# A change to a kernel

A Trainium2 kernel in raw Bass. Each change is traced through the code before it is run; then its result is given, and at the end why.

## The inputs

From the reference program:

~~~python
kernel_name = 'mk_gps_d1_gnn_r32_90b7ad'
~~~

The reference program's inputs, by name, type and shape:

~~~text
x: float32 [3125, 256]
src: int32 [50000]
dst: int32 [50000]
L0_gnn_W1: float32 [256, 512]
L0_gnn_b1: float32 [512]
L0_gnn_g1: float32 [512]
L0_gnn_bt1: float32 [512]
L0_gnn_W2: float32 [512, 256]
L0_gnn_b2: float32 [256]
L0_gnn_g2: float32 [256]
L0_gnn_bt2: float32 [256]
L0_gnn_eps_gin: float32 []
L0_mix_Wq: float32 [4, 256, 256]
L0_mix_Wk: float32 [4, 256, 256]
L0_mix_Wv: float32 [4, 256, 256]
L0_mix_Wo: float32 [4, 256, 256]
L0_mix_bo: float32 [4, 256]
L0_mix_ln1_g: float32 [4, 256]
L0_mix_ln1_b: float32 [4, 256]
L0_mix_W1: float32 [4, 256, 1024]
L0_mix_b1: float32 [4, 1024]
L0_mix_W2: float32 [4, 1024, 256]
L0_mix_b2: float32 [4, 256]
L0_mix_ln2_g: float32 [4, 256]
L0_mix_ln2_b: float32 [4, 256]
L0_ffn_router_w: float32 [8, 256]
L0_ffn_w1: float32 [8, 256, 256]
L0_ffn_b1: float32 [8, 256]
L0_ffn_w2: float32 [8, 256, 256]
L0_ffn_b2: float32 [8, 256]
~~~

## The kernel

This version passes the check below. Parts that the changes do not touch are left out, as marked.

~~~python
from contextlib import ExitStack
import concourse.bass as bass
from concourse import mybir
F32 = mybir.dt.float32
F16 = mybir.dt.float16
I32 = mybir.dt.int32
U32 = mybir.dt.uint32
ALU = mybir.AluOpType
ACT = mybir.ActivationFunctionType
AX = mybir.AxisListType.X
ds = bass.ds
N, D, L, E = 3125, 256, 4, 8
P = 128
TT = 125
TG = 5
GT = TT * TG
NG = N // GT
NT = N // TT
KC = D // P
FF = 4 * D
FC = FF // P
HEADS, DH = 8, 32
SCALE = DH ** -0.25
# ... lines 24 to 31 left out
GF = 2 * D
GC = GF // P
W_UP = 64.0
K_UP = 256.0
C_DOWN = 1.0 / (W_UP * K_UP)
PARTS = ((0, 375), (375, 250))
# ... lines 38 to 43 left out
def build(nc, a, stop=""):
    ctx = ExitStack()
    with ctx:
        def sb(name, shape, dt):
            return ctx.enter_context(nc.sbuf_tensor(name, shape, dt))
        def sem(name):
            return ctx.enter_context(nc.semaphore(name))
        X = sb("X", [TT, NT * D], F32)
        Z = sb("Z", [TT, (NT + 1) * D], F32)
        ft32 = sb("FT", [P, KC * N], F32)[:, :]
        FT = ft32.bitcast(F16).rearrange("p (s c n) -> p s c n", s=2, c=KC)
        KV = sb("KV", [P, 12800], F32)
        WAs = sb("WAs", [P, 2, WA], F16)
        wb32 = sb("WBs", [P, WB], F32)[:, :]
        hid32 = sb("HID", [P, FC * GT], F32)[:, :]
        WBs = wb32.bitcast(F16).rearrange("p (s n) -> p s n", s=2)
        HID = hid32.bitcast(F16).rearrange("p (s c n) -> p s c n", s=2, c=FC)
        H1 = sb("H1", [TT, TG, D], F32)
        QS = sb("QS", [TT, TG, D], F32)
# ... lines 63 to 70 left out
        IDF = sb("IDF", [P, P], F32)
        MASK = sb("MASK", [P, P], F32)
        EPSB = sb("EPSB", [TT, 2], F32)
# ... lines 74 to 80 left out
        KSUM = sb("KSUM", [P, KC, NG], F32)
# ... lines 82 to 84 left out
        CTX = hid32[:, 4000:4000 + KC * P].bitcast(F16).rearrange("p (s c n) -> p s c n", s=2, c=KC)
        M = sb("M", [P, 2, KC, D], F16)
        KR = KV[:, 0:KC * N].rearrange("p (c n) -> p c n", c=KC)
        V = KV[:TT, KC * N:KC * N + NT * D].bitcast(F16).rearrange("p (s n) -> p s n", s=2)
        KE = hid32[:, 0:KC * GT].rearrange("p (c n) -> p c n", c=KC)
        KT = hid32[:TT, KC * GT:KC * GT + 2 * TG * P].bitcast(F16).rearrange(
            "p (s m j c) -> p s m j c", s=2, m=KC, j=TG)
        XIN = QS
# ... lines 93 to 112 left out
        IOTA = sb("IOTA", [P, TT], F16)
        IDXR = sb("IDXR", [P, RING, 4], I32)
        LOC = sb("LOC", [P, RING, 2], F32)
        OH = sb("OH", [P, RING, 2, TT], F16)
        GAT = KV[:, 0:RING * 2 * D].bitcast(F16).rearrange("p (r c n) -> p r c n", r=RING, c=2)
        GPR = sb("GPR", [P, 3 * GC + 3 * KC], F32)
        GW1 = wb32[:, 0:KC * GF]
        TH = KV[:, 0:GC * N].rearrange("p (c n) -> p c n", c=GC)
        ZT = hid32[:, 0:KC * GT].rearrange("p (c n) -> p c n", c=KC)
# ... lines 122 to 124 left out
        BVE = sb("BVE", [P, 4, GC], F32)
        ID64 = sb("ID64", [TT, TT], F16)
        MWC = 8195
        MWS = MWC // NG
        MW = KV[:, 0:MWC].bitcast(F16).rearrange("p (s n) -> p s n", s=2)
        STM = wb32[:, KC * GF:KC * GF + MWS]
        RW = sb("RW", [P, 2, KC * E], F16)
        RWF = wb32[:, 3600:3600 + 2 * KC * E].rearrange("p (s n) -> p s n", s=2)
        EB1 = sb("EB1", [P, E * KC], F32)
# ... lines 134 to 139 left out
        CB = Z[:, 9 * NT * E:10 * NT * E].rearrange("p (t e) -> p t e", e=E)
        CBG = wb32[:TT, 3560:3560 + TG * E]
        CT = wb32[:E, 2670:2670 + GT]
        XHL = QN[:, :, :].bitcast(F16)
        FFP = ctx.enter_context(nc.psum_tensor("FFP", [P, 4, 512], F32))
        PT = ctx.enter_context(nc.psum_tensor("PT", [P, 2, 512], F32))
        TM = ctx.enter_context(nc.psum_tensor("TM", [P, 2, 512], F32))
        KTP = [b.rearrange("p b c -> p (b c)")[:TT, :TG * P].rearrange("p (j c) -> p j c", j=TG)
# ... lines 148 to 162 left out
        UX, U1, U2, U3 = Unit("x"), Unit("1"), Unit("2"), Unit("3")
        names = """list_step bn_step x_loaded x_used xn_hl_hi xn_hl_lo xn_stored z_init consts consts0 prm0_loaded prm_loaded wa_loaded wa_used wa_split wb_loaded wb_used wb_split k_mm k_evac k_max v_hi q_max qv_mm qv_evac q_exp q_sum q_rinv q_norm q_turned q_hi q_lo kmax_all k_bias ke ke_turned kt_hi kt_lo ctx_zero ctx_mm ctx_acc ctx_lo m_mm m_lo ao_mm ao_evac f1_mm g_hi g_lo f2_mm f2_evac eps_ready out_stored xhl_free held dst_loaded cnt cnt_mm g_list list_ready consts1 bias_step oh_loc oh_done agg_mm agg_add gw_loaded zs z_turned zt t_mm t_evac t_stat bn_mv bn_b xhl_loaded xhl_used th_relu th_hi th_lo y_mm y_evac y_stat r_relu r_turned x1 x_in_loaded x_in_used x_plus mw_loaded mw_used mw_split rw_lo x_tok log_mm log rt comb cbg cb_turned ct cb_mm cb_add e1_mm eg_hi eg_lo e2_mm e_out""".split()
        S = {n: sem(n) for n in names}
# ... lines 166 to 168 left out
        def hold(engine, semaphore, value):
            engine.wait_ge(semaphore, value)
            engine.sem_inc(S["held"], 1)
        def xt(t):
            return X[:, ds(t * D, D)]
        def ft(part, k, off, w):
            return FT[:, part, k, ds(off, w)]
        @block.sync
        def _(sp):
# ... lines 178 to 192 left out
            def store_xn(g):
                sp.wait_ge(S["xn_hl_lo"], g + 1)
                sp.dma_start(a["xn_hl"].rearrange("(g j p) d -> g p j d", g=NG, j=TG)[ds(g, 1)]
                             .rearrange("a p j d -> p (a j) d"), XHL).then_inc(S["xn_stored"], 16)
                sp.wait_ge(S["xn_stored"], 16 * g + 16)
                sp.sem_inc(S["xhl_free"], 1)
# ... lines 199 to 213 left out
            with sp.Fori(0, L) as l:
                sp.wait_ge(U1.lo, 15 * l + 13)
# ... lines 216 to 226 left out
                with sp.Fori(0, NG - 1) as g:
                    next_wa(l, g)
                    edges_of(l * NG + g + 1)
                next_wa(l, NG - 1)
            sp.wait_ge(S["f2_evac"], L * NG * TG + 1)
            sp.dma_start(GW1, a["gw1"]).then_inc(S["gw_loaded"], 16)
            sp.dma_start(GPR[:, :], a["gprm"]).then_inc(S["gw_loaded"], 16)
            sp.dma_start(RWF[:, 0, :], a["rw"]).then_inc(S["gw_loaded"], 16)
# ... lines 235 to 247 stand in the diff
                sp.wait_ge(S["e_out"], g * (E * TG) + E * TG + 1)
                sp.dma_start(a["out"].rearrange("(g j p) d -> g p j d", g=NG, j=TG)[ds(g, 1)].rearrange("a p j d -> p (a j) d"),
# ... lines 250 to 261 stand in the diff
            pool.sem_inc(S["wb_used"], 1)
            pool.sem_inc(S["q_norm"], 1)
            pool.sem_inc(S["x_tok"], 1)
            pool.memset(EXPO[:, :], -0.5).then_inc(S["consts0"], 1)
            pool.memset(IDF[:, :], 0.0).then_inc(S["consts0"], 1)
            pool.memset(MASK[:, :], 1.0).then_inc(S["consts0"], 1)
            pool.memset(SELF, W_UP).then_inc(S["consts0"], 1)
            pool.iota(KIDI[:, :], pattern=[[P, 2]], base=0, channel_multiplier=1).then_inc(S["consts0"], 1)
            pool.iota(IOTI, pattern=[[1, TT]], base=0, channel_multiplier=0).then_inc(S["consts0"], 1)
            pool.iota(R8I[:, :], pattern=[[-1, E]], base=E, channel_multiplier=0).then_inc(S["consts0"], 1)
# ... lines 272 to 277 left out
            pool.affine_select(out=SELF, in_=SELF, compare_op=ALU.is_ge, fill=0.0, base=0,
                               pattern=[[-2, L], [0, TT]], channel_multiplier=1).then_inc(S["consts0"], 1)
            pool.wait_ge(S["consts0"], 10)
            pool.affine_select(out=SELF, in_=SELF, compare_op=ALU.is_ge, fill=0.0, base=1,
                               pattern=[[2, L], [0, TT]], channel_multiplier=-1).then_inc(S["consts1"], 1)
            hold(pool, S["consts1"], 1)
# ... lines 284 to 289 left out
            pool.memset(Z[:, NT * D:(NT + 1) * D], 0.0).then_inc(S["consts"], 1)
            pool.memset(ONES, 1.0).then_inc(S["consts"], 1)
            pool.memset(CNT[:, 0:1], 0.0).then_inc(S["consts"], 1)
            pool.memset(CNT[:, NT:NT + 1], float(ER)).then_inc(S["consts"], 1)
            pool.tensor_scalar(ID64[:, :], IDF[:TT, :TT], W_UP, 0.0, ALU.mult, ALU.add).then_inc(S["consts"], 1)
            def rstd(U, u):
                hold(pool, U.moments, (u + 1) * TG)
                pool.tensor_scalar(U.VE[:, :], U.MV[:, :, 1], 1.0, EPS, ALU.mult, ALU.add).then_inc(U.scales, 1)
                pool.wait_ge(U.scales, 3 * u + 1)
                pool.tensor_tensor(U.RS[:, :], U.VE[:, :], EXPO[:TT, 0:TG], ALU.pow).then_inc(U.scales, 1)
                pool.wait_ge(U.scales, 3 * u + 2)
                pool.tensor_tensor(U.MR[:, :], U.MV[:, :, 0], U.RS[:, :], ALU.mult).then_inc(U.scales, 1)
            def split_a(i, g):
                hold(pool, S["wa_split"], 3 * i + 1)
                pool.tensor_scalar(STA[:, :], STA[:, :], W_UP, 0.0, ALU.mult, ALU.add).then_inc(S["wa_split"], 1)
# ... lines 305 to 333 left out
            hold(pool, S["xn_stored"], 16 * NG)
            with pool.Fori(0, L) as l:
                with pool.Fori(0, NG) as g:
                    n = l * NG + g
                    pool.wait_ge(S["q_turned"], n * 3 + 1)
                    for j in range(TG):
                        pool.wait_ge(S["q_rinv"], n * TG + j + 1)
                        pool.tensor_tensor(QN[:, j, :].rearrange("p (h c) -> p h c", h=HEADS),
                                           QS[:, j, :].rearrange("p (h c) -> p h c", h=HEADS),
                                           RINV[:, j, :].unsqueeze(2).to_broadcast([TT, HEADS, DH]), ALU.mult)\
                            .then_inc(S["q_norm"], 1)
                    split_b(n, g)
                hold(pool, S["ke"], (l + 1) * NG * KC)
                gathers(l * NG, range(0, 6))
                rstd(U2, l * NG)
                gathers(l * NG, range(6, RING))
                with pool.Fori(0, NG - 1) as g:
                    n = l * NG + g
                    gathers(n + 1, range(0, 9))
                    rstd(U2, n + 1)
                    gathers(n + 1, range(9, RING))
                    rstd(U1, n + NG)
                    split_a(n + NG, g)
                split_a(l * NG + 2 * NG - 1, NG - 1)
                rstd(U1, l * NG + 2 * NG - 1)
            def bn_scales(i, chunks, g0, b0):
                pool.wait_ge(S["bn_mv"], (GC, GC + KC)[i])
                pool.tensor_scalar(BVE[:, 0, :chunks], BMV[:, :chunks, 1], 1.0, EPS, ALU.mult, ALU.add).then_inc(S["bn_step"], 1)
                pool.wait_ge(S["bn_step"], 4 * i + 1)
                pool.tensor_tensor(BVE[:, 1, :chunks], BVE[:, 0, :chunks], EXPO[:, :chunks], ALU.pow).then_inc(S["bn_step"], 1)
                pool.wait_ge(S["bn_step"], 4 * i + 2)
                pool.tensor_tensor(BVE[:, 2, :chunks], BVE[:, 1, :chunks], GPR[:, g0:g0 + chunks], ALU.mult).then_inc(S["bn_step"], 1)
                pool.wait_ge(S["bn_step"], 4 * i + 3)
                pool.tensor_tensor(BVE[:, 0, :chunks], BVE[:, 2, :chunks], BMV[:, :chunks, 0], ALU.mult).then_inc(S["bn_step"], 1)
                pool.wait_ge(S["bn_step"], 4 * i + 4)
                pool.tensor_tensor(BVE[:, 3, :chunks], GPR[:, b0:b0 + chunks], BVE[:, 0, :chunks], ALU.subtract).then_inc(S["bn_b"], 1)
            pool.wait_ge(S["gw_loaded"], 80)
            pool.tensor_scalar(RWF[:, 1, :], RWF[:, 0, :], W_UP, 0.0, ALU.mult, ALU.add).then_inc(S["rw_lo"], 1)
            pool.wait_ge(S["rw_lo"], 1)
# ... lines 373 to 402 stand in the diff
            pe.sem_inc(S["ke_turned"], 2)
            pe.sem_inc(S["ctx_mm"], 2)
            for c in ("y_mm", "cb_mm"):
                pe.sem_inc(S[c], 1)
            pe.sem_inc(S["r_turned"], 1)
            pe.sem_inc(S["z_turned"], 1)
            pe.sem_inc(S["agg_mm"], RING)
            for U in (U1, U2, U3):
                pe.sem_inc(U.turned, 1)
            def turn(U, u, H, free, pairs=(0, 1, 2)):
                for i in pairs:
# ... lines 414 to 417 left out
                    for t in range(w // TT):
                        for c in range(KC):
                            last = pe.transpose(PT[:, i % 2, c * 250 + t * TT:c * 250 + (t + 1) * TT],
                                                H[:, 2 * i + t, c * P:(c + 1) * P], IDF[:TT, :TT])
                    last.then_inc(U.turned, 1)
            def mm3(out, lhs, rhs, chunks, more=False):
                for k in range(chunks):
                    for s, (x, y) in enumerate(PASSES):
                        last = pe.matmul(out, lhs(x, k), rhs(y, k), start=(k == 0 and s == 0),
                                         stop=(not more and k == chunks - 1 and s == len(PASSES) - 1))
                return last
            pe.wait_ge(S["consts"], 10)
            pe.wait_ge(S["cnt"], NT - 1)
            pe.matmul(TM[:, 0, 0:NT + 1], ONES[:TT], CNT[:, :], start=True, stop=True).then_inc(S["cnt_mm"], 1)
            pe.wait_ge(S["g_list"], 6)
            pe.matmul(TM[:, 1, :], ONES, DIAG.rearrange("p w h n -> p (w h n)"), start=True, stop=True).then_inc(S["cnt_mm"], 1)
            pe.wait_ge(S["list_ready"], 3)
            with pe.Fori(0, NG - 1) as g:
                turn(U1, g, H1, {0: (U1.lo, g * 3 + 1), 2: (U1.lo, g * 3 + 2)})
            def bias(out, l, w):
                return pe.matmul(out, SEL[:, ds(l, 1), :].rearrange("p a c -> p (a c)"), BIAS[:, w * D:(w + 1) * D],
                                 start=False, stop=True)
            def k_product(l, g, n):
                pe.wait_ge(U1.lo, 3 * n + 4)
                pe.wait_ge(S["k_evac"], 4 * n + 1)
                for m in range(KC):
                    for p, (off, w) in enumerate(PARTS):
# ... lines 445 to 453 left out
            def turn_q(n, pairs=(0, 1, 2)):
                for i in pairs:
# ... lines 456 to 459 left out
                    for t in range(w // TT):
                        for c in range(KC):
                            last = pe.transpose(PT[:, i % 2, c * 250 + t * TT:c * 250 + (t + 1) * TT],
# ... lines 463 to 476 left out
            def aggregate(n, u, free):
                pe.wait_ge(S["oh_done"], n * RING + 2 * u + 2)
                pe.wait_ge(*free)
                for h in range(2):
                    r = 2 * u + h
                    pe.wait_ge(gathered[u], 64 * n + 64)
                    for c in range(2):
                        for s in range(2):
                            last = pe.matmul(TM[:TT, u % 2, h * D:(h + 1) * D], OH[:, r, c, :], GAT[:, r, c, s * D:(s + 1) * D],
# ... lines 486 to 528 left out
            with pe.Fori(0, L) as l:
# ... lines 530 to 546 left out
                def turn_k(g, m):
# ... lines 548 to 550 left out
                    for j in range(TG):
                        last = pe.transpose(KTP[m][:, j, :], KE[:, m, j * TT:(j + 1) * TT], IDF[:, :])
                    last.then_inc(S["ke_turned"], 1)
                def context(g, m):
# ... lines 555 to 557 left out
                    for j in range(TG):
                        for s, (x, y) in enumerate(PASSES):
                            last = pe.matmul(TM[:, m, :P], V[:, x, ds(g * (TG * D) + (j * D + m * P), P)],
# ... lines 561 to 575 left out
                for m in range(KC):
                    for s, (x, y) in enumerate(PASSES):
                        last = pe.matmul(FFP[:, 0, m * D:(m + 1) * D], CTX[:, x, m, :],
# ... lines 579 to 592 left out
            with pe.Fori(0, NG) as g:
                for i, (off, w) in enumerate(PAIRS):
                    pe.wait_ge(S["zs"], g + 1)
                    pe.wait_ge(S["zt"], 3 * g + 1 + (1 if i == 2 else 0))
                    for t in range(w // TT):
                        for c in range(KC):
                            last = pe.transpose(PT[:, i % 2, c * 250 + t * TT:c * 250 + (t + 1) * TT],
                                                H1[:, 2 * i + t, c * P:(c + 1) * P], IDF[:TT, :TT])
                    last.then_inc(S["z_turned"], 1)
                pe.wait_ge(S["zt"], 3 * g + 4)
                for m in range(GC):
                    for p, (off, w) in enumerate(PARTS):
                        pe.wait_ge(S["t_evac"], 8 * g + 2 * m + p + 1)
                        for k in range(KC):
                            last = pe.matmul(FFP[:, 2 * (m % 2) + p, :w], GW1[:, k * GF + m * P:k * GF + (m + 1) * P],
                                             ZT[:, k, off:off + w], start=(k == 0), stop=(k == KC - 1))
                        last.then_inc(S["t_mm"], 1)
            pe.wait_ge(S["wa_split"], 3 * (L + 1) * NG)
            with pe.Fori(0, NG) as g:
                pe.wait_ge(S["th_lo"], g * GC + GC)
                pe.wait_ge(S["xhl_loaded"], 16 * g + 16)
                for m in range(KC):
                    for p, (off, w) in enumerate(PARTS):
                        pe.wait_ge(S["y_evac"], 4 * g + 2 * m + p + 1)
                        out = FFP[:, 2 * m + p, :w]
                        for k in range(GC):
                            for s, (x, y) in enumerate(PASSES):
                                pe.matmul(out, WAs[:, x, k * D + m * P:k * D + (m + 1) * P], HID[:, y, k, off:off + w],
                                          start=(k == 0 and s == 0), stop=False, skip_group_check=True)
                        tiles = range(off // TT, (off + w) // TT)
                        for j in tiles:
                            for s in range(2):
                                last = pe.matmul(FFP[:, 2 * m + p, j * TT - off:(j + 1) * TT - off],
                                                 XHL[:, j, s * D + m * P:s * D + (m + 1) * P], ID64[:, :],
                                                 start=False, stop=(j == tiles[-1] and s == 1), skip_group_check=True)
                        last.then_inc(S["y_mm"], 1)
            with pe.Fori(0, NG) as g:
                pe.wait_ge(S["r_relu"], KC * (g + 1))
                for j in range(TG):
                    if j != 1:
                        pe.wait_ge(S["x1"], g * TG + (j if j else 1))
                    for c in range(KC):
                        last = pe.transpose(TM[:TT, j % 2, c * P:(c + 1) * P], ZT[:, c, j * TT:(j + 1) * TT], IDF[:, :])
                    last.then_inc(S["r_turned"], 1)
            pe.wait_ge(S["rw_lo"], 3)
            with pe.Fori(0, NG) as g:
                turn(U3, g, H1, {0: (U3.lo, 3 * g + 1), 2: (U3.lo, 3 * g + 2)})
                pe.wait_ge(U3.lo, 3 * g + 4)
                pe.wait_ge(S["log"], g + 1)
                for j in range(TG):
# ... lines 643 to 680 stand in the diff
            def split_hi(stage, loaded, W, w, split, i, g):
                act.wait_ge(loaded, 16 * i + 16)
                act.activation(W[:, 0, ds(g * w, w)], stage[:, :], ACT.Copy, scale=W_UP).then_inc(split, 1)
            def split_hi_a(i, g):
                split_hi(STA, S["wa_loaded"], WAs, WAS, S["wa_split"], i, g)
            def ln_hi(U, u, g, scale, bias, pairs=(0, 1, 2)):
                for i in pairs:
                    off, w = PAIRS[i]
                    act.wait_ge(U.turned, 3 * u + i + 2)
                    for c in range(KC):
                        ps = PT[:, i % 2, c * 250:c * 250 + w]
                        act.activation(ft(0, c, g * GT + off, w), ps, ACT.Identity,
                                       bias=bias[:, c:c + 1], scale=scale[:, c:c + 1]).then_inc(U.hi, 1)
                        act.activation(ps, ps, ACT.Identity,
                                       bias=bias[:, c:c + 1], scale=scale[:, c:c + 1]).then_inc(U.hi, 1)
            act.wait_ge(S["prm0_loaded"], 48)
            act.activation(EPSB[:, 1:2], EPSB[:, 0:1], ACT.Identity, bias=1.0, scale=1.0).then_inc(S["eps_ready"], 1)
            act.wait_ge(S["eps_ready"], 1)
            def rows_of_xn(g):
                for j in range(TG):
# ... lines 701 to 703 left out
                    act.activation(XHL[:, j, 0:D], xt(g * TG + j), ACT.Copy).then_inc(S["xn_hl_hi"], 1)
                    act.activation(Z[:, ds(g * (TG * D) + j * D, D)], xt(g * TG + j), ACT.Copy,
                                   scale=EPSB[:, 1:2]).then_inc(S["z_init"], 1)
            rows_of_xn(0)
            split_hi_a(0, 0)
            with act.Fori(1, NG) as g:
                rows_of_xn(g)
                split_hi_a(g, g)
                ln_hi(U1, g - 1, g - 1, PR0[:, 0:KC], PR0[:, KC:2 * KC])
            def q_hi(g, n, pairs=(0, 1, 2)):
                for i in pairs:
                    off, w = PAIRS[i]
                    act.wait_ge(S["q_turned"], 3 * n + i + 2)
                    act.activation(FT[:, 0, :, ds(g * GT + off, w)],
                                   PT[:, i % 2, 0:500].rearrange("p (c w) -> p c w", c=KC)[:, :, :w],
                                   ACT.Copy, scale=W_UP).then_inc(S["q_hi"], 1)
            def phase_a(l, g, n, with_q, with_ln=False):
                for m in range(KC):
                    for p, (off, w) in enumerate(PARTS):
# ... lines 723 to 744 left out
            def gelu(n):
                for m in range(FC):
                    for p, (off, w) in enumerate(PARTS):
                        ps = FFP[:, 2 * (m % 2) + p, :w]
                        act.wait_ge(S["f1_mm"], 16 * n + 2 * m + p + 1)
                        act.activation(HID[:, 0, m, off:off + w], ps, ACT.Gelu, bias=PRM[:, 8 + m:9 + m],
                                       scale=1 / W_UP).then_inc(S["g_hi"], 1)
                        act.activation(ps, ps, ACT.Gelu, bias=PRM[:, 8 + m:9 + m],
                                       scale=1 / W_UP).then_inc(S["g_hi"], 1)
            with act.Fori(0, L) as l:
# ... lines 755 to 759 left out
                def k_exp(g, m):
                    act.wait_ge(S["ke_turned"], (l * NG + g) * KC + m + 1)
                    act.activation(KE[:, m, :], KR[:, m, ds(g * GT, GT)], ACT.Exp, bias=NKB[:, m:m + 1],
                                   scale=SCALE / W_UP, accum_out=KSUM[:, m, ds(g, 1)]).then_inc(S["ke"], 1)
# ... lines 764 to 782 left out
                hold(act, S["m_mm"], l + 1)
# ... lines 784 to 787 left out
                with act.Fori(1, NG - 1) as g:
                    n = l * NG + g
                    gelu(n)
                    ln_hi(U1, n + NG - 1, g - 1, PRM[:, 0:2], PRM[:, 2:4])
# ... lines 792 to 794 left out
                ln_hi(U1, n0 + 2 * NG - 2, NG - 2, PRM[:, 0:2], PRM[:, 2:4])
                split_hi_a(n0 + 2 * NG - 1, NG - 1)
            act.sem_inc(S["zt"], 1)
            act.sem_inc(S["t_evac"], 4)
            act.sem_inc(S["y_evac"], 4)
            act.sem_inc(S["ct"], 1)
            act.wait_ge(S["gw_loaded"], 80)
            with act.Fori(0, NG) as g:
                for i, (off, w) in enumerate(PAIRS):
                    act.wait_ge(S["z_turned"], 3 * g + i + 2)
                    act.activation(ZT[:, :, off:off + w],
                                   PT[:, i % 2, 0:500].rearrange("p (c w) -> p c w", c=KC)[:, :, :w],
                                   ACT.Copy).then_inc(S["zt"], 1)
                for m in range(GC):
                    for p, (off, w) in enumerate(PARTS):
                        act.wait_ge(S["t_mm"], 8 * g + 2 * m + p + 1)
                        act.activation(TH[:, m, ds(g * GT + off, w)], FFP[:, 2 * (m % 2) + p, :w], ACT.Identity,
                                       bias=GPR[:, m:m + 1]).then_inc(S["t_evac"], 1)
            act.wait_ge(S["bn_b"], 1)
            with act.Fori(0, NG) as g:
                for m in range(GC):
                    act.activation(TH[:, m, ds(g * GT, GT)], TH[:, m, ds(g * GT, GT)], ACT.Relu,
                                   bias=BVE[:, 3, m:m + 1], scale=BVE[:, 2, m:m + 1]).then_inc(S["th_relu"], 1)
                hold(act, S["y_mm"], 4 * g + 1)
                for m in range(GC):
                    hold(act, S["th_relu"], g * GC + m + 1)
                    act.activation(HID[:, 0, m, :], TH[:, m, ds(g * GT, GT)], ACT.Copy).then_inc(S["th_hi"], 1)
                for m in range(KC):
                    for p, (off, w) in enumerate(PARTS):
                        act.wait_ge(S["y_mm"], 4 * g + 2 * m + p + 2)
# ... lines 825 to 835 stand in the diff
                    act.activation(FT[:, 0, :, ds(g * GT + off, w)],
                                   PT[:, i % 2, 0:500].rearrange("p (c w) -> p c w", c=KC)[:, :, :w],
# ... lines 838 to 860 stand in the diff
                         ("f2_evac", 1), ("g_lo", 1)):
                v.sem_inc(S[s], c)
            v.sem_inc(U1.lo, 1)
            v.sem_inc(U2.lo, 1)
            v.sem_inc(U3.lo, 1)
            v.sem_inc(S["oh_loc"], RING)
            v.sem_inc(S["agg_add"], 1)
            for c in ("x1", "log", "cb_add", "e_out"):
                v.sem_inc(S[c], 1)
            v.sem_inc(S["eg_lo"], 4)
            def stats(U, u, src):
                for j in range(TG):
                    v.bn_stats(U.ST[:, j, :], src(j)).then_inc(U.stats, 1)
                hold(v, U.stats, u * TG + TG)
                for j in range(TG):
                    v.bn_aggr(U.MV[:, j, :], U.ST[:, j, :]).then_inc(U.moments, 1)
            def norm(U, u, src, dst):
                v.wait_ge(U.scales, 3 * u + 3)
                for j in range(TG):
                    v.tensor_scalar(dst(j), src(j), U.RS[:, j:j + 1], U.MR[:, j:j + 1], ALU.mult,
                                    ALU.subtract).then_inc(U.h, 1)
            def ln_lo(U, u, g, pairs=(0, 1, 2)):
                for i in pairs:
                    off, w = PAIRS[i]
                    v.wait_ge(U.hi, 12 * u + 4 * (i + 1))
                    v.tensor_tensor(FT[:, 1, :, ds(g * GT + off, w)],
                                    PT[:, i % 2, 0:500].rearrange("p (c w) -> p c w", c=KC)[:, :, :w],
                                    FT[:, 0, :, ds(g * GT + off, w)], ALU.subtract).then_inc(U.lo, 1)
            tile_of = lambda g: lambda j: X[:, ds(g * (TG * D) + j * D, D)]
            def first_norms(g, before, after):
                norm(UX, g, tile_of(g), tile_of(g))
                if after:
                    hold(v, S["x_loaded"], 16 * g + 32)
                    stats(UX, g + 1, tile_of(g + 1))
                if before:
                    v.wait_ge(U1.turned, 3 * (g - 1) + 1)
                    norm(U1, g - 1, tile_of(g - 1), lambda j: H1[:, j, :])
                hold(v, UX.h, (g + 1) * TG)
                stats(U1, g, tile_of(g))
                for j in range(TG):
                    v.wait_ge(S["xn_hl_hi"], g * TG + j + 1)
                    last = v.tensor_tensor(XHL[:, j, D:2 * D], tile_of(g)(j), XHL[:, j, 0:D], ALU.subtract)
                last.then_inc(S["xn_hl_lo"], 1)
                if before:
                    ln_lo(U1, g - 1, g - 1)
            hold(v, S["x_loaded"], 16)
            stats(UX, 0, tile_of(0))
# ... lines 908 to 911 left out
            for t in range(1, NT):
                v.tensor_scalar(JUNK[:, t, :], DSTF, float(t * TT), 0.0, ALU.is_lt, ALU.add,
# ... lines 914 to 975 left out
            def one_hot(n, u):
# ... lines 977 to 981 left out
                for r in (2 * u, 2 * u + 1):
                    v.wait_ge(S["oh_loc"], (n + 1) * RING + r + 1)
                    for c in range(2):
                        last = v.tensor_scalar(OH[:, r, c, :], IOTA[:, :], LOC[:, r, c:c + 1], None, ALU.is_equal)
# ... lines 986 to 1054 left out
                st1 = lambda j: tile_stats(U1, n + NG, g, S["f2_evac"], n, j)
# ... lines 1056 to 1104 left out
            with v.Fori(0, L) as l:
# ... lines 1106 to 1169 left out
                normalise(U1, n4 + NG, NG - 1, H1)
            v.wait_ge(U1.h, (L + 1) * NT)
            hold(v, S["agg_add"], L * NG * RING + 1)
            with v.Fori(0, NG) as g:
                v.wait_ge(S["z_turned"], 3 * g + 1)
                v.tensor_copy(H1[:, :, :], Z[:, ds(g * (TG * D), TG * D)].rearrange("p (j d) -> p j d", j=TG)).then_inc(S["zs"], 1)
                for m in range(GC):
                    for p, (off, w) in enumerate(PARTS):
                        hold(v, S["t_evac"], 8 * g + 2 * m + p + 5)
                        v.bn_stats(BST[:, m, ds(g * 12 + p * 6, 6)], TH[:, m, ds(g * GT + off, w)]).then_inc(S["t_stat"], 1)
            v.wait_ge(S["t_stat"], NG * GC * 2)
            for m in range(GC):
                v.bn_aggr(BMV[:, m, :], BST[:, m, :]).then_inc(S["bn_mv"], 1)
            hold(v, S["bn_b"], 1)
            v.sem_inc(S["xhl_used"], 1)
            with v.Fori(0, NG) as g:
                for m in range(GC):
                    v.wait_ge(S["th_hi"], g * GC + m + 1)
                    v.tensor_tensor(HID[:, 1, m, :], TH[:, m, ds(g * GT, GT)], HID[:, 0, m, :], ALU.subtract)\
                        .then_inc(S["th_lo"], 1)
                for m in range(KC):
                    for p, (off, w) in enumerate(PARTS):
                        hold(v, S["y_evac"], 4 * g + 2 * m + p + 5)
                        v.bn_stats(BST[:, m, ds(g * 12 + p * 6, 6)], Y[:, m, ds(g * GT + off, w)]).then_inc(S["y_stat"], 1)
                v.sem_inc(S["xhl_used"], 1)
            v.wait_ge(S["y_stat"], NG * KC * 2)
            for m in range(KC):
                v.bn_aggr(BMV[:, m, :], BST[:, m, :]).then_inc(S["bn_mv"], 1)
            hold(v, S["bn_mv"], GC + KC)
            with v.Fori(0, NG) as g:
                for j in range(TG):
                    x = X[:, ds(g * (TG * D) + j * D, D)]
                    if j == 0:
# ... lines 1203 to 1215 stand in the diff
                                    PT[:, i % 2, 0:500].rearrange("p (c w) -> p c w", c=KC)[:, :, :w],
                                    FT[:, 0, :, ds(g * GT + off, w)], ALU.subtract).then_inc(U3.lo, 1)
# ... lines 1218 to 1223 stand in the diff
            v.wait_ge(S["log"], NG + 1)
            v.tensor_reduce(RM[:, 0, :], LG[:, :, :], AX, ALU.max).then_inc(S["rt"], 1)
            v.wait_ge(S["rt"], 1)
            v.tensor_tensor(wide(0), LG[:, :, :], per(0), ALU.subtract).then_inc(S["rt"], 1)
            v.wait_ge(S["rt"], 3)
            v.tensor_reduce(RM[:, 1, :], wide(1), AX, ALU.add).then_inc(S["rt"], 1)
            v.wait_ge(S["rt"], 4)
            v.reciprocal(RM[:, 2, :], RM[:, 1, :]).then_inc(S["rt"], 1)
            v.wait_ge(S["rt"], 5)
            v.tensor_tensor(wide(2), wide(1), per(2), ALU.mult).then_inc(S["rt"], 1)
            n = 6
            src = 2
            for k in range(2):
# ... lines 1237 to 1241 left out
                v.tensor_tensor(wide(4), wide(3), r8, ALU.mult).then_inc(S["rt"], 1)
# ... lines 1243 to 1247 left out
                if k == 0:
                    v.wait_ge(S["rt"], n)
                    v.scalar_tensor_tensor(wide(7), wide(5), -2.0, wide(2), ALU.mult, ALU.add).then_inc(S["rt"], 1)
# ... lines 1251 to 1253 left out
            v.tensor_tensor(RM[:, 0, :], RM[:, 3, :], RM[:, 4, :], ALU.add).then_inc(S["rt"], 1)
            v.tensor_tensor(wide(0), wide(5), wide(6), ALU.add).then_inc(S["rt"], 1)
            v.wait_ge(S["rt"], n + 2)
            v.tensor_scalar(RM[:, 1, :], RM[:, 0, :], 1e-12, None, ALU.max).then_inc(S["rt"], 1)
            v.tensor_tensor(wide(1), wide(0), wide(2), ALU.mult).then_inc(S["rt"], 1)
            v.wait_ge(S["rt"], n + 4)
            v.reciprocal(RM[:, 2, :], RM[:, 1, :]).then_inc(S["rt"], 1)
            v.wait_ge(S["rt"], n + 5)
            v.tensor_tensor(wide(3), wide(1), per(2), ALU.mult).then_inc(S["rt"], 1)
# ... lines 1263 to 1296 stand in the diff
    import concourse.bacc as bacc
    from concourse.bass_utils import run_bass_kernel_spmd
    i = {k: np.asarray(v) for k, v in inputs.items()}
    def cols(w):
        w = w.reshape(*w.shape[:-2], w.shape[-2] // P, P, w.shape[-1])
        w = np.moveaxis(w, -3, -2)
        return w.reshape(*w.shape[:-2], -1)
    def pad(w, n):
# ... lines 1305 to 1314 left out
    data = {
# ... lines 1316 to 1318 left out
        "bias": np.repeat(np.concatenate([i["L0_mix_bo"], i["L0_mix_b2"]], -1), 2, axis=0),
        "eps": i["L0_gnn_eps_gin"].reshape(1, 1),
        "wa": wa.reshape(L + 1, P, NG, WAS),
        "wb": wb.reshape(L, P, NG, WBS),
# ... lines 1323 to 1341 left out
~~~

## The check

Each version is built for the chip and then run in the instruction-level simulator with its race detector on. The run must end, and the outputs must be finite and agree with the reference within bounds. A version can fail by a data race, a semaphore race, a deadlock, NaN or inf, wrong values, a read of memory that it has not written, or a refusal by the build. The simulator fills memory that was never written with NaN and refuses most reads of bytes that still belong to an earlier tile.

## Change 1, to the kernel above

~~~diff
--- before.py
+++ after.py
@@ -235,13 +235,14 @@
             sp.dma_start(EB1[:, :], a["eb1"]).then_inc(S["gw_loaded"], 16)
             sp.dma_start(EB2, a["eb2"]).then_inc(S["gw_loaded"], 16)
             with sp.Fori(0, NG) as g:
+                sp.wait_ge(S["x_in_used"], g + 1)
+                sp.dma_start(XIN[:, :, :], a["x"].rearrange("(g j p) d -> g p j d", g=NG, j=TG)[ds(g, 1)]
+                             .rearrange("a p j d -> p (a j) d")).then_inc(S["x_in_loaded"], 16)
+            with sp.Fori(0, NG) as g:
                 sp.wait_ge(S["xhl_used"], g + 1)
                 sp.dma_start(XHL, a["xn_hl"].rearrange("(g j p) d -> g p j d", g=NG, j=TG)[ds(g, 1)]
                              .rearrange("a p j d -> p (a j) d")).then_inc(S["xhl_loaded"], 16)
             with sp.Fori(0, NG) as g:
-                sp.wait_ge(S["x_in_used"], g + 1)
-                sp.dma_start(XIN[:, :, :], a["x"].rearrange("(g j p) d -> g p j d", g=NG, j=TG)[ds(g, 1)]
-                             .rearrange("a p j d -> p (a j) d")).then_inc(S["x_in_loaded"], 16)
                 sp.wait_ge(S["mw_used"], g + 1)
                 sp.dma_start(STM, a["mw"][:, ds(g, 1), :].rearrange("p a c -> p (a c)")).then_inc(S["mw_loaded"], 16)
             with sp.Fori(0, NG) as g:
@@ -250,12 +251,6 @@
                              X[:, ds(g * (TG * D), TG * D)].rearrange("p (j d) -> p j d", j=TG))\
                     .then_inc(S["out_stored"], 16)
             sp.wait_ge(S["out_stored"], 16 * NG)
-            if stop == "mix":
-                sp.wait_ge(S["f2_evac"], L * NG * TG + 1)
-                sp.wait_ge(S["xn_stored"], 16 * NG)
-                sp.dma_start(a["out"].rearrange("(t p) d -> p t d", t=NT), X[:, :].rearrange("p (t d) -> p t d", t=NT))\
-                    .then_inc(S["out_stored"], 16)
-                sp.wait_ge(S["out_stored"], 16)
         @block.gpsimd
         def _(pool):
             pool.sem_inc(S["wa_used"], 1)
@@ -373,30 +368,25 @@
             pool.tensor_copy(RW[:, 0, :], RWF[:, 1, :]).then_inc(S["rw_lo"], 1)
             pool.wait_ge(S["rw_lo"], 2)
             pool.tensor_tensor(RW[:, 1, :], RWF[:, 1, :], RW[:, 0, :], ALU.subtract).then_inc(S["rw_lo"], 1)
-            bn_scales(0, GC, GC, 2 * GC)
-            bn_scales(1, KC, 3 * GC + KC, 3 * GC + 2 * KC)
+            hold(pool, S["f2_evac"], L * NG * TG + 1)
             pool.sem_inc(S["x_in_used"], 1)
-            pool.sem_inc(S["mw_used"], 1)
             with pool.Fori(0, NG) as g:
                 xg = X[:, ds(g * TG * D, TG * D)].rearrange("p (j d) -> p j d", j=TG)
                 pool.wait_ge(S["x_in_loaded"], 16 * g + 16)
                 pool.tensor_tensor(xg, xg, XIN[:, :, :], ALU.add).then_inc(S["x_plus"], 1)
                 hold(pool, S["x_plus"], g + 1)
                 pool.sem_inc(S["x_in_used"], 1)
-                hold(pool, S["mw_loaded"], 16 * g + 16)
-                pool.tensor_scalar(STM, STM, W_UP, 0.0, ALU.mult, ALU.add).then_inc(S["mw_split"], 1)
-                hold(pool, S["mw_split"], 3 * g + 1)
-                pool.tensor_copy(MW[:, 0, ds(g * MWS, MWS)], STM).then_inc(S["mw_split"], 1)
-                pool.wait_ge(S["mw_split"], 3 * g + 2)
-                pool.tensor_tensor(MW[:, 1, ds(g * MWS, MWS)], STM, MW[:, 0, ds(g * MWS, MWS)],
-                                   ALU.subtract).then_inc(S["mw_split"], 1)
-                hold(pool, S["mw_split"], 3 * g + 3)
-                pool.sem_inc(S["mw_used"], 1)
-            with pool.Fori(0, NG) as g:
-                rstd(U3, g)
+            bn_scales(0, GC, GC, 2 * GC)
+            bn_scales(1, KC, 3 * GC + KC, 3 * GC + 2 * KC)
+            rstd(U3, 0)
+            def add_tokens(g):
                 xg = X[:, ds(g * TG * D, TG * D)].rearrange("p (j d) -> p j d", j=TG)
                 pool.wait_ge(U3.h, (g + 1) * TG)
                 pool.tensor_tensor(xg, xg, H1[:, :, :], ALU.add).then_inc(S["x_tok"], 1)
+            with pool.Fori(0, NG - 1) as g:
+                add_tokens(g)
+                rstd(U3, g + 1)
+            add_tokens(NG - 1)
         @block.tensor
         def _(pe):
             pe.sem_inc(S["q_turned"], 1)
@@ -643,38 +633,61 @@
                     last = mm3(TM[:TT, 0, j * E:(j + 1) * E], lambda x, k: ft(x, k, g * GT + j * TT, TT),
                                lambda y, k: RW[:, y, k * E:(k + 1) * E], KC)
                 last.then_inc(S["log_mm"], 1)
-            with pe.Fori(0, NG) as g:
+            def turn_combine(g):
                 pe.wait_ge(S["cbg"], g + 1)
                 pe.wait_ge(S["ct"], 2 * g + 1)
                 for j in range(TG):
                     last = pe.transpose(PT[:E, j // 4, (j % 4) * TT:(j % 4 + 1) * TT], CBG[:, j * E:(j + 1) * E], IDF[:TT, :TT])
                 last.then_inc(S["cb_turned"], 1)
+            def combine_b2(g):
                 pe.wait_ge(S["ct"], 2 * g + 3)
                 for j in range(TG):
-                    if j != 1:
-                        pe.wait_ge(S["cb_add"], g * TG + (j if j else 1))
+                    if j == 0:
+                        pe.wait_ge(S["e_out"], g * (E * TG) + 1)
+                    if j > 1:
+                        pe.wait_ge(S["cb_add"], g * TG + j)
                     pe.matmul(TM[:TT, j % 2, :D], CT[:, j * TT:(j + 1) * TT], EB2, start=True, stop=True)\
                         .then_inc(S["cb_mm"], 1)
-            pe.wait_ge(S["mw_split"], 3 * NG)
-            pe.wait_ge(S["cb_add"], NT + 1)
-            with pe.Fori(0, NG) as g:
-                with pe.Fori(0, E // 2) as h:
-                    for q in range(2):
-                        e, x = h * 2 + q, g * E + h * 2 + q
-                        for m in range(KC):
-                            pe.wait_ge(S["eg_lo"], 4 * x + 2 * m + 2)
-                            for p, (off, w) in enumerate(PARTS):
-                                mm3(FFP[:, 2 * m + p, :w],
-                                    lambda s, k: MW[:, s, ds(e * (4 * D) + (k * D + m * P), P)],
-                                    lambda s, k: ft(s, k, g * GT + off, w), KC).then_inc(S["e1_mm"], 1)
-                    for q in range(2):
-                        e, x = h * 2 + q, g * E + h * 2 + q
+                pe.wait_ge(S["cb_add"], (g + 1) * TG + 1)
+            def e1(g, e, m):
+                pe.wait_ge(S["eg_lo"], 4 * (g * E + e) + 2 * m + 2)
+                for p, (off, w) in enumerate(PARTS):
+                    mm3(FFP[:, 2 * m + p, :w],
+                        lambda s, k: MW[:, s, ds(e * (4 * D) + (k * D + m * P), P)],
+                        lambda s, k: ft(s, k, g * GT + off, w), KC).then_inc(S["e1_mm"], 1)
+            def e2(g, e, q, tiles):
+                x = g * E + e
+                for j in tiles:
+                    if j == 0:
                         pe.wait_ge(S["eg_lo"], 4 * x + 4 + 4)
-                        for j in range(TG):
-                            if j != 1:
-                                pe.wait_ge(S["e_out"], x * TG + (j if j else 1))
-                            mm3(TM[:TT, j % 2, :D], lambda s, k: HID[:, s, 2 * q + k, j * TT:(j + 1) * TT],
-                                lambda s, k: MW[:, s, ds(e * (4 * D) + (2 * D + k * D), D)], KC).then_inc(S["e2_mm"], 1)
+                    if j != 1:
+                        pe.wait_ge(S["e_out"], x * TG + (j if j else 1))
+                    mm3(TM[:TT, j % 2, :D], lambda s, k: HID[:, s, 2 * q + k, j * TT:(j + 1) * TT],
+                        lambda s, k: MW[:, s, ds(e * (4 * D) + (2 * D + k * D), D)], KC).then_inc(S["e2_mm"], 1)
+            def expert_step(g, e, q, following):
+                if following:
+                    e1(*following, 0)
+                e2(g, e, q, (0, 1))
+                if following:
+                    e1(*following, 1)
+                e2(g, e, q, (2, 3, 4))
+            def expert_group(g, last):
+                combine_b2(g)
+                with pe.Fori(0, E // 2 - 1) as h:
+                    expert_step(g, h * 2, 0, (g, h * 2 + 1))
+                    expert_step(g, h * 2 + 1, 1, (g, h * 2 + 2))
+                if not last:
+                    turn_combine(g + 1)
+                expert_step(g, E - 2, 0, (g, E - 1))
+                expert_step(g, E - 1, 1, None if last else (g + 1, 0))
+            pe.wait_ge(S["mw_used"], NG + 1)
+            pe.wait_ge(S["log"], NG + 1)
+            e1(0, 0, 0)
+            e1(0, 0, 1)
+            turn_combine(0)
+            with pe.Fori(0, NG - 1) as g:
+                expert_group(g, False)
+            expert_group(NG - 1, True)
         @block.scalar
         def _(act):
             act.sem_inc(S["k_evac"], 1)
@@ -825,11 +838,14 @@
                         act.activation(Y[:, m, ds(g * GT + off, w)], FFP[:, 2 * m + p, :w], ACT.Identity,
                                        bias=GPR[:, 3 * GC + m:3 * GC + m + 1], scale=1 / W_UP).then_inc(S["y_evac"], 1)
             act.wait_ge(S["bn_b"], 2)
+            hold(act, S["th_lo"], NG * GC)
             with act.Fori(0, NG) as g:
                 act.wait_ge(S["r_turned"], g * TG + 1)
                 for c in range(KC):
                     act.activation(ZT[:, c, :], Y[:, c, ds(g * GT, GT)], ACT.Relu, bias=BVE[:, 3, c:c + 1],
                                    scale=BVE[:, 2, c:c + 1]).then_inc(S["r_relu"], 1)
+                hold(act, S["mw_loaded"], 16 * g + 16)
+                act.activation(MW[:, 0, ds(g * MWS, MWS)], STM, ACT.Copy, scale=W_UP).then_inc(S["mw_split"], 1)
             with act.Fori(0, NG) as g:
                 for i, (off, w) in enumerate(PAIRS):
                     act.wait_ge(U3.turned, 3 * g + i + 2)
@@ -838,23 +854,35 @@
                                    ACT.Copy).then_inc(U3.hi, 1)
             act.wait_ge(S["rt"], 2)
             act.activation(RT[:, 1, :, :], RT[:, 0, :, :], ACT.Exp).then_inc(S["rt"], 1)
-            with act.Fori(0, NG) as g:
+            def combine_up(g):
                 act.wait_ge(S["cb_turned"], g + 1)
                 act.wait_ge(S["cb_mm"], g * TG + 1)
                 act.activation(CT[:, 0:4 * TT], PT[:E, 0, 0:4 * TT], ACT.Copy).then_inc(S["ct"], 1)
                 act.activation(CT[:, 4 * TT:GT], PT[:E, 1, 0:TT], ACT.Copy).then_inc(S["ct"], 1)
-            with act.Fori(0, NG) as g:
-                with act.Fori(0, E // 2) as h:
-                    for q in range(2):
-                        e, x = h * 2 + q, g * E + h * 2 + q
-                        for m in range(KC):
-                            for p, (off, w) in enumerate(PARTS):
-                                ps = FFP[:, 2 * m + p, :w]
-                                hold(act, S["e1_mm"], 4 * x + 2 * m + p + 1)
-                                act.activation(HID[:, 0, 2 * q + m, off:off + w], ps, ACT.Gelu,
-                                               bias=EB1[:, ds(e * KC + m, 1)], scale=1 / W_UP).then_inc(S["eg_hi"], 1)
-                                act.activation(ps, ps, ACT.Gelu, bias=EB1[:, ds(e * KC + m, 1)],
-                                               scale=1 / W_UP).then_inc(S["eg_hi"], 1)
+            def expert_gelu(g, e, q):
+                x = g * E + e
+                for m in range(KC):
+                    for p, (off, w) in enumerate(PARTS):
+                        ps = FFP[:, 2 * m + p, :w]
+                        hold(act, S["e1_mm"], 4 * x + 2 * m + p + 1)
+                        act.activation(HID[:, 0, 2 * q + m, off:off + w], ps, ACT.Gelu,
+                                       bias=EB1[:, ds(e * KC + m, 1)], scale=1 / W_UP).then_inc(S["eg_hi"], 1)
+                        act.activation(ps, ps, ACT.Gelu, bias=EB1[:, ds(e * KC + m, 1)],
+                                       scale=1 / W_UP).then_inc(S["eg_hi"], 1)
+            def expert_group(g, last):
+                with act.Fori(0, E // 2 - 1) as h:
+                    expert_gelu(g, h * 2 + 1, 1)
+                    expert_gelu(g, h * 2 + 2, 0)
+                if not last:
+                    combine_up(g + 1)
+                expert_gelu(g, E - 1, 1)
+                if not last:
+                    expert_gelu(g + 1, 0, 0)
+            expert_gelu(0, 0, 0)
+            combine_up(0)
+            with act.Fori(0, NG - 1) as g:
+                expert_group(g, False)
+            expert_group(NG - 1, True)
         @block.vector
         def _(v):
             for s, c in (("x_used", 1), ("qv_evac", 1), ("q_lo", 1), ("kt_lo", 2), ("ctx_acc", 2), ("ao_evac", 1),
@@ -1203,13 +1231,16 @@
                         v.wait_ge(S["x_plus"], g + 1)
                     v.wait_ge(S["r_turned"], g * TG + j + 2)
                     v.tensor_tensor(x, TM[:TT, j % 2, :D], x, ALU.add).then_inc(S["x1"], 1)
+                v.wait_ge(S["mw_split"], g + 1)
+                v.scalar_tensor_tensor(MW[:, 1, ds(g * MWS, MWS)], STM, W_UP, MW[:, 0, ds(g * MWS, MWS)], ALU.mult,
+                                       ALU.subtract).then_inc(S["mw_used"], 1)
             hold(v, S["x1"], NT + 1)
-            with v.Fori(0, NG) as g:
-                tile = lambda j: X[:, ds(g * (TG * D) + j * D, D)]
-                stats(U3, g, tile)
+            def last_norm(g, after):
                 v.wait_ge(U3.turned, 3 * g + 1)
                 v.wait_ge(S["x_tok"], g + 1)
-                norm(U3, g, tile, lambda j: H1[:, j, :])
+                norm(U3, g, tile_of(g), lambda j: H1[:, j, :])
+                if after:
+                    stats(U3, g + 1, tile_of(g + 1))
                 for i, (off, w) in enumerate(PAIRS):
                     v.wait_ge(U3.hi, 3 * g + i + 1)
                     v.tensor_tensor(FT[:, 1, :, ds(g * GT + off, w)],
@@ -1218,6 +1249,10 @@
                 v.wait_ge(S["log_mm"], g + 1)
                 v.tensor_scalar(LG[:, ds(g * TG, TG), :].rearrange("p t e -> p (t e)"), TM[:TT, 0, 0:TG * E], 1 / W_UP, None,
                                 ALU.mult).then_inc(S["log"], 1)
+            stats(U3, 0, tile_of(0))
+            with v.Fori(0, NG - 1) as g:
+                last_norm(g, True)
+            last_norm(NG - 1, False)
             wide = lambda k: RT[:, k, :, :]
             per = lambda k: RM[:, k, :].unsqueeze(2).to_broadcast([TT, NT, E])
             r8 = R8[:, :].unsqueeze(1).to_broadcast([TT, NT, E])
@@ -1263,34 +1298,55 @@
             v.wait_ge(S["rt"], n + 6)
             v.tensor_scalar(CB[:, :, :], wide(3), 1 / W_UP, None, ALU.mult).then_inc(S["comb"], 1)
             hold(v, S["comb"], 1)
-            with v.Fori(0, NG) as g:
+            def combine_tile(g):
                 v.wait_ge(S["ct"], 2 * g + 1)
                 v.tensor_copy(CBG, RT[:, 3, ds(g * TG, TG), :].rearrange("p t e -> p (t e)")).then_inc(S["cbg"], 1)
+            def expert_lo(g, e, q, m, p):
+                off, w = PARTS[p]
+                v.wait_ge(S["eg_hi"], 8 * (g * E + e) + 4 * m + 2 * p + 2)
+                v.tensor_tensor(HID[:, 1, 2 * q + m, off:off + w], FFP[:, 2 * m + p, :w],
+                                HID[:, 0, 2 * q + m, off:off + w], ALU.subtract).then_inc(S["eg_lo"], 1)
+            def expert_out(g, e, j):
+                x = g * E + e
+                xt_ = X[:, ds(g * (TG * D) + j * D, D)]
+                v.wait_ge(S["e2_mm"], x * TG + j + 1)
+                v.wait_ge(S["e_out"], x * TG + 1)
+                v.scalar_tensor_tensor(xt_, TM[:TT, j % 2, :D],
+                                       CB[:, :, :].rearrange("p t e -> p (t e)")[:, ds(g * (TG * E) + e + j * E, 1)],
+                                       xt_, ALU.mult, ALU.add).then_inc(S["e_out"], 1)
+            def expert_step(g, e, following, q):
+                lo = lambda m, p: expert_lo(*following, q, m, p) if following else None
+                lo(0, 0)
+                expert_out(g, e, 0)
+                lo(0, 1)
+                expert_out(g, e, 1)
+                lo(1, 0)
+                expert_out(g, e, 2)
+                lo(1, 1)
+                expert_out(g, e, 3)
+                expert_out(g, e, 4)
+            def expert_group(g, last):
                 for j in range(TG):
                     x = X[:, ds(g * (TG * D) + j * D, D)]
                     if j == 0:
                         v.wait_ge(S["x_tok"], g + 2)
                     v.wait_ge(S["cb_mm"], g * TG + j + 2)
                     v.tensor_tensor(x, TM[:TT, j % 2, :D], x, ALU.add).then_inc(S["cb_add"], 1)
-            hold(v, S["cb_add"], NT + 1)
-            with v.Fori(0, NG) as g:
-                with v.Fori(0, E // 2) as h:
-                    for q in range(2):
-                        x = g * E + h * 2 + q
-                        for m in range(KC):
-                            for p, (off, w) in enumerate(PARTS):
-                                v.wait_ge(S["eg_hi"], 8 * x + 4 * m + 2 * p + 2)
-                                v.tensor_tensor(HID[:, 1, 2 * q + m, off:off + w], FFP[:, 2 * m + p, :w],
-                                                HID[:, 0, 2 * q + m, off:off + w], ALU.subtract).then_inc(S["eg_lo"], 1)
-                    for q in range(2):
-                        e, x = h * 2 + q, g * E + h * 2 + q
-                        for j in range(TG):
-                            xt_ = X[:, ds(g * (TG * D) + j * D, D)]
-                            v.wait_ge(S["e2_mm"], x * TG + j + 1)
-                            v.wait_ge(S["e_out"], x * TG + 1)
-                            v.scalar_tensor_tensor(xt_, TM[:TT, j % 2, :D],
-                                                   CB[:, :, :].rearrange("p t e -> p (t e)")[:, ds(g * (TG * E) + e + j * E, 1)],
-                                                   xt_, ALU.mult, ALU.add).then_inc(S["e_out"], 1)
+                hold(v, S["cb_add"], (g + 1) * TG + 1)
+                with v.Fori(0, E // 2 - 1) as h:
+                    expert_step(g, h * 2, (g, h * 2 + 1), 1)
+                    expert_step(g, h * 2 + 1, (g, h * 2 + 2), 0)
+                if not last:
+                    combine_tile(g + 1)
+                expert_step(g, E - 2, (g, E - 1), 1)
+                expert_step(g, E - 1, None if last else (g + 1, 0), 0)
+            combine_tile(0)
+            for m in range(KC):
+                for p in range(2):
+                    expert_lo(0, 0, 0, m, p)
+            with v.Fori(0, NG - 1) as g:
+                expert_group(g, False)
+            expert_group(NG - 1, True)
 _SHAPES = {}
 def kernel(**inputs):
     import numpy as np
~~~

### Trace

1. Hunks in order.
 - Sync: the `x_in` loads into XIN (= QS) move to their own loop before the `xhl` loads. The `mw` loads into STM stay in a loop that waits on `mw_used`. The `stop == "mix"` block goes.
 - Pool: `hold` on `f2_evac` and the adds X += XIN now come before `bn_scales`. The line `pool.sem_inc(S["mw_used"], 1)` and the whole MW split are removed. The `rstd(U3)` and token-add loop is skewed by one group.
 - PE: combine transposes (PT), b2 products (TM), and e1 (FFP) and e2 (TM) products are interleaved. The gate `mw_split >= 3*NG` becomes `mw_used >= NG + 1`.
 - ACT: `hold` on `th_lo`, then MW hi is written from STM inside the r_relu loop. The expert gelu is pipelined.
 - DVE: MW lo by `scalar_tensor_tensor`, incrementing `mw_used`. The U3 stats are skewed. The CBG copy, b2 adds, expert lo and expert out are interleaved.

2. Sync, first loop. `x_in_used >= g + 1`: Pool gives the credit after `hold(pool, S["f2_evac"], L * NG * TG + 1)`, 101 with L=4, NG=5, TG=5. DVE's preset 1 plus 100 evacuations reach it. Pool reaches this line after `gw_loaded >= 80`, five DMAs of 16 which Sync issues before the loop. g=0 needs 1, g=2 needs 3, g=4 needs 5; Pool adds one per group. The loop finishes and Sync goes on to the `xhl` loads.

3. Is X free when Pool adds? The f2 evacuations are complete, and the earlier `rstd(U1, ...)` waited for the last moments. The last `normalise(U1, n4 + NG, NG - 1, H1)` follows those scales. If it reads X of group 4, nothing printed orders that read before Pool's add at g=4: Pool does not wait for `U1.h`, and formerly `bn_mv` gave that order through DVE. The body of `normalise` is left out, so its source is not shown. This stays a possible race resting on an unseen line.

4. The `xhl` loads: `xhl_used` gets 1 from DVE after `hold(v, S["bn_b"], 1)`, then one per group. Pool's `bn_scales(0, ...)` waits `bn_mv >= 4`, which DVE reaches from the TH statistics without needing Pool's later work. `bn_b` 1 follows. The y products run on `th_lo` and `xhl_loaded`, `bn_mv` reaches 6, and `bn_b` reaches 2. No cycle here.

5. ACT after `bn_b >= 2`: `hold(act, S["th_lo"], NG * GC)` asks 20. PE waits `g * GC + GC` on the same semaphore, and DVE adds 4 per group for 5 groups, so 20 is met. MW and TH both start at KV column 0; TH's last DVE reads are those `th_lo` subtractions, so this hold closes the reuse of KV.

6. The `mw` chain, g=0. Sync: `sp.wait_ge(S["mw_used"], g + 1)` needs 1 before `dma_start(STM, ...)`. ACT: `hold(act, S["mw_loaded"], 16 * g + 16)` needs 16 before writing MW hi and incrementing `mw_split`. DVE: `v.wait_ge(S["mw_split"], g + 1)` needs 1 before the instruction with `.then_inc(S["mw_used"], 1)`. Who supplies the first `mw_used`? The removed Pool line did; no added line does.

7. Could a preset sit elsewhere?
 - Pool's start prints `wa_used`, `wb_used`, `q_norm`, `x_tok`.
 - PE's start prints `q_turned`, `ke_turned`, `ctx_mm`, `y_mm`, `cb_mm`, `r_turned`, `z_turned`, `agg_mm` and the turned units.
 - ACT's prints `k_evac` and, later, `zt`, `t_evac`, `y_evac`, `ct`.
 - DVE's tuple runs from `x_used` to `g_lo`, followed by the unit lo semaphores, `oh_loc`, `agg_add`, `x1`, `log`, `cb_add`, `e_out`, `eg_lo`. None is `mw_used`.
 - Left-out lines are unchanged by the diff. A second preset there would have let the old Sync load g=1 overwrite STM, on count 2, before Pool had read group 0, so the passing version speaks against one.

8. By hand: `mw_used` is 0 and Sync stands at wait 1. `mw_loaded` stays 0. ACT issues r_relu of group 0 and stands at 16. DVE performs the x1 adds of group 0 and stands at `mw_split >= 1`. PE enters group 1 of the r_turned loop and waits for `r_relu >= 4`, while only 2 have come. Pool has finished `bn_scales` and waits in `rstd(U3, 0)` for moments DVE has not made. All five engines are stopped for ever.
 Even if the loop had run, DVE adds 5 to `mw_used`, while PE asks `NG + 1` = 6. That count confirms a preset of 1 was assumed.

9. Remaining places, briefly.
 - MW lo: STM, MW hi and output are SBUF starting at partition 0, so DVE has no differing quadrants. Its value W_UP*STM − hi matches the old split.
 - Expert skew: HID slots alternate, q=0 for e=0, q=1 for e=1. For x=1, m=0, e1 waits `eg_lo >= 4*1 + 2` = 6: preset 4 plus both lo parts of x=0's m=0, so its FFP banks are free. For e=7 to the next group's e=0, x runs 7 to 8 and the count continues.
 - e2: TM j=0 waits `e_out >= x*TG + 1`, and j=4 waits x*TG + 4. That covers the previous use of bank j%2, which evacuation of tile j−2 needs at x*TG + j. b2 of group 1 waits `e_out >= 41`, all of group 0 plus the preset.
 - `add_tokens(g)` comes before `rstd(U3, g + 1)`. DVE does stats g+1 after norm g without waiting for `x_tok`, so nothing circular arises.
 - CT: `combine_up(g + 1)` waits `cb_mm >= (g + 1)*5 + 1`, met by group g's b2 products and the preset.

10. Weighing: the possible X race of step 3 depends on an unprinted body. The missing first `mw_used` credit stops Sync on every schedule, before any MW byte is loaded, and the other engines pile up behind it. The forecast is a hang.

Verdict before the run: it deadlocks (chance of passing: 3 in 100).

### Result

The version failed with a data race.

~~~text
RaceCondition: Single-core race (core 0)
WRITE(X) without proper synchronization with prior op READ(X) which is DVE instruction #3149, but this WRITE is only synchronized with DVE instructions through #3148.
Prior Instruction I-10003 : DVE TensorScalarPtr wait:S[ln1_scales]>=R[DVE_tmp_10000] out=[dt.float32@H1_set:[[1280, 125], [1, 256]]] in=[dt.float32@X_set+5120:[[6400, 125], [1, 256]], dt.float32@RS1_set:[[5, 125], [1, 1]], dt.float32@MR1_set:[[5, 125], [1, 1]]] op0=AluOpType.mult reverse0=False op1=AluOpType.subtract reverse1=False apply_transpose=False is_tensor_scalar_addr=False is_scalar_tensor_tensor=False is_tensor_tensor_scan=False negate_second_output=False  update:S[ln1_h]++1
Current Instruction I-1401 :  PL TensorTensor out=[dt.float32@X_set:R[Pool_tmp_1408][[6400, 125], [1, 1280]]] in=[dt.float32@X_set:R[Pool_tmp_1408][[6400, 125], [1, 1280]], dt.float32@QS_set:[[1280, 125], [1, 1280]]] op=AluOpType.add  update:S[x_plus]++1
~~~

## Trying a fix

Step 3 names this pair: DVE #3149 reads `X_set+5120`, group 4, incrementing `ln1_h`; Pool's I-1401 writes X after `f2_evac` and the last moments, without waiting for `ln1_h`. Pool needs `U1.h` at `(L + 1) * NT`, 125. Step 8's missing `mw_used` credit is restored too, on DVE, which now increments it.

~~~diff
--- before.py
+++ after.py
@@ -370,4 +370,5 @@
             pool.tensor_tensor(RW[:, 1, :], RWF[:, 1, :], RW[:, 0, :], ALU.subtract).then_inc(S["rw_lo"], 1)
             hold(pool, S["f2_evac"], L * NG * TG + 1)
+            hold(pool, U1.h, (L + 1) * NT)
             pool.sem_inc(S["x_in_used"], 1)
             with pool.Fori(0, NG) as g:
@@ -894,5 +895,5 @@
             v.sem_inc(S["oh_loc"], RING)
             v.sem_inc(S["agg_add"], 1)
-            for c in ("x1", "log", "cb_add", "e_out"):
+            for c in ("x1", "log", "cb_add", "e_out", "mw_used"):
                 v.sem_inc(S[c], 1)
             v.sem_inc(S["eg_lo"], 4)
~~~

DVE reaches 125 on `U1.h` with nothing further from Pool, so the new hold orders every old X read before the adds without a cycle. The credit lets Sync load STM once; five DVE increments then reach the 6 that PE asks. Risks are a left-out preset of `mw_used`, which would allow an early overwrite of STM, and a left-out user of bytes now filled earlier. The printed counts otherwise close. Chance of passing: 82 in 100.

The patched version passed the check.

The check passed, so the two edits together suffice; neither ran alone, and the patched version was not run on a chip. The hold on `U1.h` cures the race: Pool waits for the reads themselves. It gives up the overlap of the XIN loads with the last norms, since it stands before the first credit. The kept hold on `f2_evac` appears redundant beside it. The `mw_used` credit rests on the count of steps 7 and 8; no run showed that hang.

## Why change 1 failed

The rule behind the race message: a write must be ordered after the completion of every earlier read of its bytes on another engine. A signal that only lets such a read start gives no such order. The Trainium skill's page on the architecture agrees that engines synchronize only through semaphores.

In the passing kernel the adds stood after `bn_scales(0, ...)`. It waits for `bn_mv`, which DVE increments only after `v.wait_ge(U1.h, (L + 1) * NT)`.

A second fault, found by count and not shown by a run: a ring of waits needs its first credit from outside, and `mw_used` had none once Pool's preset was removed.

On a chip the two accesses to X are unordered too. Five loads and four adds probably delay the add of group 4, and whether this norm's result is still used hangs on lines left out.

The trace in hindsight. Step 3 had the right pair, but left it as "a possible race resting on an unseen line", and step 10 ranked it below the hang. The assumption was that a certain hang outranks an order that is merely missing. The checker reports a missing order at the access, and Pool's adds come before any MW load, so the race is met first. The source of the norm could be inferred: `first_norms` prints `norm(U1, g - 1, tile_of(g - 1), lambda j: H1[:, j, :])`, and DVE's own `v.wait_ge(U1.h, (L + 1) * NT)` marks the norms that Pool no longer waited for.

The hang of steps 6 to 8 appears real in the failing version, though no run showed it: no printed line gives `mw_used` its first credit. The patched version has that credit among DVE's presets, and its pass fits the argument of step 7 against a second preset in the left-out lines. The counts 101, 6 for `eg_lo` and 41 for `e_out` hold when recounted.

To carry over. When a write moves ahead of a wait, list every earlier access to its bytes that the wait covered, directly or through other engines, and find what still orders the completion of each before the write. If the race detector would meet that access before a later hang, rank the missing order first.
